# A change to a kernel

A Trainium2 kernel in raw Bass. Each change is traced through the code before it is run; then its result is given, and at the end why.

## The inputs

The reference program's inputs, by name, type and shape:

~~~text
L0_attn_x: float32 [16, 256, 128]
L0_attn_Wqkv: float32 [128, 3072]
L0_attn_Wout: float32 [1024, 128]
L0_attn_bout: float32 [128]
L0_ffn_ln1_w: float32 [128]
L0_ffn_ln2_w: float32 [128]
L0_ffn_wqkv: float32 [192, 128]
L0_ffn_wo: float32 [128, 128]
L0_ffn_gate_w: float32 [8, 128]
L0_ffn_w13: float32 [8, 512, 128]
L0_ffn_w2: float32 [8, 128, 256]
L1_attn_Wq: float32 [128, 1024]
L1_attn_Wk: float32 [128, 1024]
L1_attn_Wv: float32 [128, 1024]
L1_attn_Wg: float32 [128, 1024]
L1_attn_bg: float32 [1024]
L1_attn_Wo: float32 [1024, 128]
L1_attn_ln1_w: float32 [128]
L1_attn_ln1_b: float32 [128]
L1_attn_ln2_w: float32 [128]
L1_attn_ln2_b: float32 [128]
L1_attn_W1: float32 [128, 512]
L1_attn_b1: float32 [512]
L1_attn_W2: float32 [512, 128]
L1_attn_b2: float32 [128]
L1_ffn_Wg: float32 [128, 8]
L1_ffn_bg: float32 [8]
L1_ffn_W1: float32 [8, 128, 512]
L1_ffn_b1: float32 [8, 512]
L1_ffn_W2: float32 [8, 512, 128]
L1_ffn_b2: float32 [8, 128]
~~~

## The kernel

This version passes the check below. Parts that the changes do not touch are left out, as marked.

~~~python
from contextlib import ExitStack
import concourse.bass as bass
import numpy as np
from concourse import mybir
B, N, D = 16, 256, 128
P = 128
NT = N // P
H, DH = 16, 64
NP = H // 2
INNER = H * DH
NHF, NKV, HD = 16, 4, 8
GR = NHF // NKV
E = 8
F0 = 256
F1 = 512
CH = 64
NC = N // CH
V1 = HD + 1
V0 = DH + 1
NEG = -3.0e38
SEGMENTS = [("AB", 1), ("ABC", 1), ("ABCD", B - 2), ("CD", 1), ("D", 1)]
RING = 7
def uses_in_order(stages):
    names = []
    def moe0(e):
        if "B" in stages:
            if e < E:
                names.extend([f"a{e}", f"b{e}"])
            if e:
                names.append(f"y{e - 1}")
    def moe1(e):
        if "D" in stages:
            if e < E:
                names.extend([f"h{e}0", f"h{e}1"])
            if e:
                names.append(f"yy{e - 1}")
    def z_inputs():
        if "C" in stages:
            names.append("zT")
    def z_products(t):
        if "C" in stages:
            names.extend([f"z{t}0", f"z{t}1"])
# ... lines 43 to 75 left out
    if "C" in stages:
# ... lines 77 to 90 left out
        names += [f"s{t}{c}" for t in range(NT) for c in range(2)]
        names += [f"la{j}" for j in range(4)]
        moe0(5)
        names += [f"st{n}{hh}" for n in range(NC - 1) for hh in range(2)]
        names += ["gate1"]
        moe0(6)
        names += [f"o{j}" for j in range(4)]
        names += ["wo1", "ohT"]
        moe0(7)
        names += ["z2T", "b2y", "f0", "f1"]
# ... lines 101 to 120 left out
PLANS, USES = psum_plan()
PER = {
    "A": {"act_chain": 5, "dve_chain": 45, "eg_ready": 1, "ek": 4, "eq": 4, "h2_ready": 1, "k0_part": 3, "k0_ready": 1,
          "lg_ready": 1, "ln0_rstd": 1, "ln0_stat": 1, "ones_ready": 1, "rden_ready": 2, "q0_part": 3, "q0_ready": 1, "rms0_rstd": 1,
          "rms0_stat": 1, "rms2_rstd": 1, "rope_ready": 1, "x_free": 1, "x_ready": 1, "xn_ready": 1, "xr_ready": 1},
    "B": {"dve_chain": 10, "sg_ready": 1},
    "C": {"a_ready": 2, "act_chain": 8, "at3_ready": 2, "cd_ready": 1, "dec_half": 4, "dve_chain": 37, "ez_clamped": 2,
          "gelu_half": 2, "kd_part": 3, "kd_ready": 1, "ks": 4, "ln1_rstd": 1, "ln1_stat": 1, "ln1b_rstd": 1, "ln1b_stat": 1,
          "ln2_rstd": 1, "ln2_stat": 1, "oh_ready": 1, "qd_part": 1, "qd_ready": 1, "qn_part": 3, "qn_ready": 1, "rk_ready": 1,
          "rq_ready": 4, "sq_done": 4, "ssk_ready": 1, "z1_ready": 1, "z2_ready": 1},
    "D": {"dve_chain": 1, "ew0_free": 4, "ew0_ready": 4, "ew1_free": 4, "ew1_ready": 4, "out_ready": 1, "sg1_ready": 1},
}
def in_body(stages, name):
    return sum(PER[s].get(name, 0) for s in stages)
def build(nc, A, out, debug=None):
    dt = mybir.dt
    f32, b16 = dt.float32, dt.bfloat16
    ALU, ACT, AX = mybir.AluOpType, mybir.ActivationFunctionType, mybir.AxisListType
    ctx = ExitStack()
    with ctx:
        def sb(name, shape, d=f32):
            return ctx.enter_context(nc.sbuf_tensor(name, shape, d))
# ... lines 143 to 166 left out
        identb = sb("identb", [P, P], b16)
        cmask = sb("cmask", [P, 3, P], b16)
        dmask = sb("dmask", [P, 8, CH], b16)
        zerob = sb("zerob", [P, 512], b16)
        ones3 = sb("ones3", [3, P], b16)
        samehead = sb("samehead", [P, P])
        iota8 = sb("iota8", [P, E])
# ... lines 174 to 196 left out
        big = sb("big", [P, 2 * INNER + NT * H * V0 + 2 * INNER])
        reg = sb("reg", [P, 12 * 512])
        kvb = sb("kvb", [P, NP, 2 * V0])
        pbd = sb("pbd", [P, NT, 2, NP, P])
        st = sb("st", [P, NC - 1, NP, P])
        cd = sb("cd", [P, NP, NC])
        v9 = sb("v9_s", [P, NT, NKV, 32])
        ones32 = sb("ones32", [P, 32])
# ... lines 205 to 207 left out
        v_tok = big[:, 2 * INNER:2 * INNER + NT * H * V0].rearrange("p (t h v) -> p t h v", t=NT, v=V0)
# ... lines 209 to 224 left out
        kd = reg[:, 0:2048].rearrange("p (t f) -> p t f", t=NT)
        at3 = reg[:, 0:2048].rearrange("p (t h c) -> p t h c", t=NT, h=H)
        el = reg[:, 2048:4096].rearrange("p (a n) -> p a n", a=NP)
        sqT = el
        ks_row = big[:, 2048:4096]
        ks = ks_row.rearrange("p (t f) -> p t f", t=NT)
        kT = reg[:, 4096:6144].rearrange("p (a n) -> p a n", a=NP)
        oT1 = kT
# ... lines 233 to 236 left out
        psum = ctx.enter_context(nc.psum_tensor("psum", [P, 8, 512], f32))
        sems = {}
        def sem(name):
            if name not in sems:
                sems[name] = ctx.enter_context(nc.semaphore(name))
            return sems[name]
# ... lines 243 to 245 left out
        def segment(n, i):
            now.update(n=n, i=i, plan=PLANS[n], stages=SEGMENTS[n][0], count={})
        def rows_before(stage):
            return sum(times for stages, times in SEGMENTS[:now["n"]] if stage in stages)
        def row(stage):
            return now["i"] + rows_before(stage)
        def bank(use):
            return psum[:, now["plan"][use][0], :]
        def given(name, n=1, by=1):
            before = sum(times * in_body(stages, name) for stages, times in SEGMENTS[:now["n"]])
            return sem(name), now["i"] * (in_body(now["stages"], name) * by) + (before + n) * by
        def signals(name):
            now["count"][name] = now["count"].get(name, 0) + 1
            return sem(name), 1
        def chained(name):
            return given(name, now["count"][name])
        def bank_uses(use, more):
            b, n = now["plan"][use]
            return now["i"] * USES[now["n"]][b] + n + more
        def fills(use):
            return sem(f"bank{now['plan'][use][0]}_full"), 1
        def filled(use):
            return sem(f"bank{now['plan'][use][0]}_full"), bank_uses(use, 0)
        def frees(use):
            return sem(f"bank{now['plan'][use][0]}_free"), 1
        def emptied(use):
            return sem(f"bank{now['plan'][use][0]}_free"), bank_uses(use, 0)
        def read_out(use):
            return sem(f"bank{now['plan'][use][0]}_free"), bank_uses(use, 1)
        def checked():
            for name, n in now["count"].items():
                assert n == in_body(now["stages"], name), (now["stages"], name, n)
        def kd_b16(i):
            return reg[0:1, i * 512:(i + 1) * 512].bitcast(b16)
        blk = ctx.enter_context(nc.Block())
        NLOAD, NFIRST = [0], [0]
        @blk.sync
        def _(sp):
            def load_first(dst, src):
                NFIRST[0] += 1
                sp.dma_start(dst, src).then_inc(sem("first_weights"), 16)
            def load(dst, src):
                NLOAD[0] += 1
                sp.dma_start(dst, src).then_inc(sem("weights"), 16)
# ... lines 290 to 324 left out
            def body():
                if "A" in now["stages"] and now["n"]:
                    sp.wait_ge(*given("x_free"))
                    sp.dma_start(x[:, :, :], A["x"][row("A")].rearrange("(t p) d -> p t d", p=P)).then_inc(sem("x_ready"), 16)
                if "D" in now["stages"]:
                    for e in range(E):
                        sp.wait_ge(*given(f"ew{e % 2}_free", e // 2 + 1))
                        sp.dma_start(ew[:, e % 2, :], A["ew"][e]).then_inc(sem(f"ew{e % 2}_ready"), 16)
                    sp.wait_ge(*given("out_ready"))
                    sp.dma_start(out[row("D")].rearrange("(t p) d -> p t d", p=P), y2[:, :, :]).then_inc(sem("stored"), 16)
# ... lines 335 to 343 left out
        @blk.gpsimd
        def _(g):
            g.memset(kvb[:, :, :], 0.0).then_inc(sem("zeros"), 1)
            g.memset(st[:, :, :, :], 0.0).then_inc(sem("zeros"), 1)
            g.memset(pbd[:, :, :, :, :], 0.0).then_inc(sem("zeros"), 1)
            g.memset(zerob[:, :], 0.0).then_inc(sem("zeros"), 1)
            g.memset(v9[:, :, :, :], 0.0).then_inc(sem("zeros"), 1)
            g.memset(ones32[:, :], 1.0).then_inc(sem("zeros"), 1)
            g.memset(mneg[:, :, :], 0.0).then_inc(sem("zeros"), 1)
            def attention1():
                g.wait_ge(*given("cd_ready"))
                for half in range(2):
                    s = slice(4 * half, 4 * half + 4)
                    ins = nc.gpsimd.tensor_tensor(el[:, s, :], el[:, s, :], qt[:, s, :], ALU.mult)
                    ins.then_inc(*signals("qd_ready" if half else "qd_part"))
            def body():
                if "C" in now["stages"]:
                    attention1()
                checked()
            for n, (stages, times) in enumerate(SEGMENTS):
                if times == 1:
                    segment(n, 0)
                    body()
                else:
                    with g.Fori(0, times) as i:
                        segment(n, i)
                        body()
        @blk.tensor
        def _(pe):
            mm = nc.tensor.matmul
            def tr(dst, src, idn=None):
                k = src.shape[0]
                return nc.tensor.transpose(dst, src, ident[0:k, 0:k])
            for b in range(RING):
                pe.sem_inc(sem(f"bank{b}_free"), 1)
            pe.wait_ge(sem("first_weights"), 16 * NFIRST[0])
            pe.wait_ge(sem("zeros"), 7)
            def moe0(e):
                if "B" not in now["stages"]:
                    return
                if e < E:
                    for name, off in (("a", 0), ("b", F0)):
                        pe.wait_ge(*emptied(f"{name}{e}"))
                        for c in range(2):
                            last = mm(bank(f"{name}{e}")[:, c * N:(c + 1) * N], w13T[:, e, off + c * P:off + (c + 1) * P], hT[:, :], start=True, stop=True)
                        last.then_inc(*fills(f"{name}{e}"))
                if e:
                    pe.wait_ge(*read_out(f"b{e - 1}"))
                    pe.wait_ge(*emptied(f"y{e - 1}"))
                    for t in range(NT):
                        for c in range(2):
                            last = mm(bank(f"y{e - 1}")[:, t * P:(t + 1) * P], g0[:, (e - 1) % 2, c, t * P:(t + 1) * P], w2T[:, e - 1, c, :], start=(c == 0), stop=(c == 1))
                    last.then_inc(*fills(f"y{e - 1}"))
# ... lines 397 to 415 left out
            def z_inputs():
                if "C" not in now["stages"]:
                    return
                pe.wait_ge(*given("z1_ready"))
                pe.wait_ge(*emptied("zT"))
                for t in range(NT):
                    tr(bank("zT")[:, t * P:(t + 1) * P], xn1[:, t, :])
                for t in range(NT):
                    last = tr(bank("zT")[:, N + t * P:N + (t + 1) * P], xr1[:, t, :])
                last.then_inc(*fills("zT"))
            def z_products(t):
                if "C" not in now["stages"]:
                    return
                if t == 0:
                    pe.wait_ge(*read_out("zT"))
                for c in range(2):
                    pe.wait_ge(*emptied(f"z{t}{c}"))
                    mm(bank(f"z{t}{c}"), ones3[:, :], bg3[:, c * 512:(c + 1) * 512], start=True, stop=False)
                    mm(bank(f"z{t}{c}"), xT[:, 1, t * P:(t + 1) * P], lqkvg[:, 3 * INNER + c * 512:3 * INNER + (c + 1) * 512],
                       start=False, stop=True).then_inc(*fills(f"z{t}{c}"))
# ... lines 436 to 551 left out
                    pe.sem_inc(sem("tiles_open"), 1)
# ... lines 553 to 583 left out
            def attention1():
# ... lines 585 to 605 left out
                for t in range(NT):
                    for c in range(2):
                        pe.wait_ge(*emptied(f"tk{t}{c}"))
                        mm(bank(f"tk{t}{c}"), zT[:, t * P:(t + 1) * P], lqkvg[:, INNER + c * 512:INNER + (c + 1) * 512],
                           start=True, stop=True).then_inc(*fills(f"tk{t}{c}"))
                moe0(3)
                for t in range(NT):
                    pe.wait_ge(*given("at3_ready", t + 1))
                    for c in range(2):
                        pe.wait_ge(*emptied(f"d{t}{c}"))
                        mm(bank(f"d{t}{c}"), identb[:, :], dmask[:, :, :], start=True, stop=False)
                        mm(bank(f"d{t}{c}"), strict[:, :], at3[:, t, c::2, :], start=False, stop=True).then_inc(*fills(f"d{t}{c}"))
                for t in range(NT):
                    for c in range(2):
                        pe.wait_ge(*emptied(f"te{t}{c}"))
                        mm(bank(f"te{t}{c}"), strict[:, :], a_tok[:, t, c * 512:(c + 1) * 512], start=True, stop=True).then_inc(*fills(f"te{t}{c}"))
                for t in range(NT):
                    for c in range(2):
                        pe.wait_ge(*emptied(f"tv{t}{c}"))
                        mm(bank(f"tv{t}{c}"), zT[:, t * P:(t + 1) * P], lqkvg[:, 2 * INNER + c * 512:2 * INNER + (c + 1) * 512], start=True, stop=True).then_inc(*fills(f"tv{t}{c}"))
                moe0(4)
                pe.wait_ge(*read_out("lk3"))
                pe.wait_ge(*given("qn_ready"))
                for t in range(NT):
                    for c in range(2):
                        pe.wait_ge(*emptied(f"s{t}{c}"))
                        mm(bank(f"s{t}{c}"), identb[:, :], zerob[:, :], start=True, stop=False)
                        for ch in range(2):
                            for pr in range(NP):
                                cc = t * P + ch * CH
                                last = mm(bank(f"s{t}{c}")[ch * CH:(ch + 1) * CH, pr * CH:(pr + 1) * CH],
                                          kT[c * DH:(c + 1) * DH, pr, cc:cc + CH], qt[c * DH:(c + 1) * DH, pr, cc:cc + CH],
                                          start=False, stop=(pr == NP - 1))
                        last.then_inc(*fills(f"s{t}{c}"))
                for j in range(4):
                    pe.wait_ge(*emptied(f"la{j}"))
                    for a in range(2):
# ... lines 643 to 645 left out
                moe0(5)
                pe.wait_ge(*given("kd_ready"))
                pe.wait_ge(*read_out("tv11"))
                for n in range(NC - 1):
                    t, r0 = n // 2, (n % 2) * CH
                    for hh in range(2):
                        pe.wait_ge(*emptied(f"st{n}{hh}"))
                        for a in range(4):
                            pr = 4 * hh + a
                            last = mm(bank(f"st{n}{hh}")[:, a * P:(a + 1) * P], kd[r0:r0 + CH, t, pr * P:(pr + 1) * P],
                                      v_tok[r0:r0 + CH, t, 2 * pr:2 * pr + 2, 0:DH], start=True, stop=True)
                        last.then_inc(*fills(f"st{n}{hh}"))
                pe.wait_ge(*emptied("gate1"))
                for t in range(NT):
                    last = mm(bank("gate1")[:, t * E:(t + 1) * E], x1T[:, t * P:(t + 1) * P], mg[:, :], start=True, stop=True)
                last.then_inc(*fills("gate1"))
                moe0(6)
                pe.wait_ge(*read_out("s11"))
                pe.wait_ge(*given("qd_ready"))
                pe.wait_ge(*read_out("st21"))
                for j in range(4):
                    pe.wait_ge(*emptied(f"o{j}"))
                    mm(bank(f"o{j}"), identb[:, :], zerob[:, :], start=True, stop=False)
                    for a in range(2):
                        for t in range(NT):
                            for c in range(2):
                                pr = 2 * j + a
                                mm(bank(f"o{j}")[c * DH:(c + 1) * DH, a * N + t * P:a * N + (t + 1) * P],
                                   v_tok[:, t, 2 * pr + c, 0:DH], pbd[:, t, c, pr, :], start=False, stop=False)
                    for a in range(2):
                        for n in range(1, NC):
                            pr = 2 * j + a
                            last = mm(bank(f"o{j}")[:, a * N + n * CH:a * N + (n + 1) * CH], st[:, n - 1, pr, :],
                                      el[:, pr, n * CH:(n + 1) * CH], start=False, stop=(a == 1 and n == NC - 1))
                    last.then_inc(*fills(f"o{j}"))
                pe.wait_ge(*read_out("o3"))
                pe.wait_ge(*emptied("wo1"))
                for t in range(NT):
                    for pr in range(NP):
# ... lines 685 to 738 left out
        def _(act):
            af = nc.scalar.activation
            def rstd(name, src, dst, scale, bias):
                act.wait_ge(*given(f"{name}_stat"))
                af(dst, src, ACT.Ln, scale=scale, bias=bias).then_inc(*signals("act_chain"))
                act.wait_ge(*chained("act_chain"))
                af(dst, dst, ACT.Exp, scale=-0.5).then_inc(*signals(f"{name}_rstd"))
# ... lines 746 to 748 left out
            def moe0(e):
                if "B" not in now["stages"]:
                    return
                if e < E:
                    act.wait_ge(*filled(f"a{e}"))
                    if e >= 2:
                        act.wait_ge(*filled(f"y{e - 2}"))
                    af(g0[:, e % 2, :, :], bank(f"a{e}").rearrange("p (c n) -> p c n", c=2), ACT.Silu).then_inc(*frees(f"a{e}"))
                else:
                    act.wait_ge(*read_out(f"y{E - 1}"))
                    af(sg[:, :, :], acc0[:, :, :], ACT.Silu).then_inc(*signals("sg_ready"))
                act.preload_act_table_set("natural_log_exp_and_others")
# ... lines 761 to 777 left out
            def norms1():
                if "C" not in now["stages"]:
                    return
                rstd("ln1", small[:, 1:4:2], small[:, 4:6], 1.0, eps)
                rstd("ln1b", small[:, 1:4:2], small[:, 4:6], 1.0, eps)
            def z_products(t):
                if "C" not in now["stages"]:
                    return
                for c in range(2):
                    act.wait_ge(*filled(f"z{t}{c}"))
                    af(a_tok[:, t, c * 512:(c + 1) * 512], bank(f"z{t}{c}"), ACT.Exp, scale=-1.0).then_inc(*frees(f"z{t}{c}"))
# ... lines 789 to 837 left out
            def attention1():
# ... lines 839 to 846 left out
                for j in range(4):
                    act.wait_ge(*filled(f"lq{j}"))
                    src = bank(f"lq{j}").rearrange("p (a n) -> p a n", a=2)
                    af(sqT[:, 2 * j:2 * j + 2, :], src, ACT.Square).then_inc(*signals("sq_done"))
                    af(qt[:, 2 * j:2 * j + 2, :], src, ACT.Copy).then_inc(*frees(f"lq{j}"))
                for j in range(4):
                    act.wait_ge(*filled(f"lk{j}"))
                    af(kT[:, 2 * j:2 * j + 2, :], bank(f"lk{j}").rearrange("p (a n) -> p a n", a=2), ACT.Copy).then_inc(*frees(f"lk{j}"))
                for t in range(NT):
                    act.wait_ge(*given("ez_clamped", t + 1))
                    af(a_tok[:, t, :], a_tok[:, t, :], ACT.Ln, bias=1.0).then_inc(*signals("a_ready"))
                for j in range(4):
                    sj = sqT[:, 2 * j:2 * j + 2, :]
                    act.wait_ge(*read_out(f"nq{j}"))
                    af(sj, sj, ACT.Ln, scale=1e6).then_inc(*signals("act_chain"))
                    act.wait_ge(*chained("act_chain"))
                    af(sj, sj, ACT.Exp, scale=-0.5).then_inc(*signals("rq_ready"))
                for t in range(NT):
                    for c in range(2):
                        act.wait_ge(*filled(f"tk{t}{c}"))
                        af(ks[:, t, c * 512:(c + 1) * 512], bank(f"tk{t}{c}"), ACT.Square).then_inc(*signals("ks"))
                moe0(3)
                act.wait_ge(*given("ssk_ready"))
                af(small[:, 96:128], small[:, 96:128], ACT.Ln, scale=1e6).then_inc(*signals("act_chain"))
                act.wait_ge(*chained("act_chain"))
                af(small[:, 96:128], small[:, 96:128], ACT.Exp, scale=-0.5).then_inc(*signals("rk_ready"))
                for t in range(NT):
                    for c in range(2):
                        act.wait_ge(*filled(f"d{t}{c}"))
                        for ch in range(2):
                            rows = slice(ch * CH, (ch + 1) * CH)
                            src = bank(f"d{t}{c}")[rows, :].rearrange("p (a n) -> p a n", a=NP)
                            ins = af(pbd[rows, t, c, :, ch * CH:(ch + 1) * CH], src, ACT.Exp, scale=-1.0 / DH)
                            if ch == 0:
                                ins.then_inc(*signals("dec_half"))
                        ins.then_inc(*frees(f"d{t}{c}"))
                for t in range(NT):
                    for c in range(2):
                        act.wait_ge(*filled(f"te{t}{c}"))
                        af(kd[:, t, c * 512:(c + 1) * 512], bank(f"te{t}{c}"), ACT.Exp, scale=-1.0).then_inc(*frees(f"te{t}{c}"))
                moe0(4)
                for j in range(4):
                    act.wait_ge(*filled(f"la{j}"))
                    af(el[:, 2 * j:2 * j + 2, :], bank(f"la{j}").rearrange("p (a n) -> p a n", a=2), ACT.Exp, scale=-1.0).then_inc(*frees(f"la{j}"))
                moe0(5)
                moe0(6)
                for j in range(4):
                    act.wait_ge(*filled(f"o{j}"))
                    af(oT1[:, 2 * j:2 * j + 2, :], bank(f"o{j}").rearrange("p (a n) -> p a n", a=2), ACT.Copy).then_inc(*frees(f"o{j}"))
                moe0(7)
                rstd("ln2", small[:, 1:4:2], small[:, 4:6], 1.0, eps)
                for j in range(2):
                    act.wait_ge(*filled(f"f{j}"))
                    for a in range(2):
                        c = 2 * j + a
                        ins = af(g1[:, c, :], bank(f"f{j}")[:, a * N:(a + 1) * N], ACT.Gelu, bias=cols[:, 4 + c:5 + c])
                        if a == 0:
                            ins.then_inc(*signals("gelu_half"))
                    ins.then_inc(*frees(f"f{j}"))
                act.preload_act_table_set("natural_log_exp_and_others")
# ... lines 907 to 930 left out
        def _(dve):
            v = nc.vector
            def carry():
                v.memset(small[:, 511:512], 0.0)
            def stats(src, name):
                for t in range(NT):
                    v.bn_stats(small[:, 16 + 6 * t:22 + 6 * t], src[:, t, :]).then_inc(*signals("dve_chain"))
                    dve.wait_ge(*chained("dve_chain"))
                    if t == NT - 1:
                        carry()
                for t in range(NT):
                    ins = v.bn_aggr(small[:, 2 * t:2 * t + 2], small[:, 16 + 6 * t:22 + 6 * t])
                ins.then_inc(*signals(f"{name}_stat"))
                dve.wait_ge(*given(f"{name}_stat"))
            def normed(dst, src, name, ready=None):
                stats(src, name)
                dve.wait_ge(*given(f"{name}_rstd"))
                for t in range(NT):
                    ins = v.tensor_scalar(dst[:, t, :], src[:, t, :], small[:, 2 * t:2 * t + 1], small[:, 4 + t:5 + t], ALU.subtract, ALU.mult)
                    if t == NT - 1 and ready:
                        ins.then_inc(*signals(ready))
                    else:
                        ins.then_inc(*signals("dve_chain"))
                        dve.wait_ge(*chained("dve_chain"))
            def tok(ap):
                return ap.rearrange("p (t d) -> p t d", t=NT)
            dve.wait_ge(sem("bg_loaded"), 16)
            ch0 = [0]
            def step(ins):
                ch0[0] += 1
                ins.then_inc(sem("setup_chain"), 1)
                dve.wait_ge(sem("setup_chain"), ch0[0])
# ... lines 963 to 967 left out
            v.tensor_copy(kd_b16(2), rest).then_inc(sem("bg_split"), 1)
            dve.wait_ge(sem("bg3_ready"), 48)
            dve.wait_ge(sem("first_weights"), 16 * NFIRST[0])
            dve.wait_ge(sem("zeros"), 7)
            dve.sem_inc(sem("x_free"), 1)
            dve.sem_inc(sem("ew0_free"), 1)
            dve.sem_inc(sem("ew1_free"), 1)
# ... lines 975 to 980 left out
            def moe0(e):
                if "B" not in now["stages"]:
                    return
                if e < E:
                    dve.wait_ge(*filled(f"b{e}"))
                    dve.wait_ge(*read_out(f"a{e}"))
                    gs = g0[:, e % 2, :, :]
                    v.tensor_tensor(gs, gs, bank(f"b{e}").rearrange("p (c n) -> p c n", c=2), ALU.mult).then_inc(*frees(f"b{e}"))
                if e:
                    dve.wait_ge(*filled(f"y{e - 1}"))
                    for t in range(NT):
                        ins = v.scalar_tensor_tensor(out=acc0[:, t, :], in0=bank(f"y{e - 1}")[:, t * P:(t + 1) * P], scalar=gw[:, t, e - 1:e],
                                                     in1=(x2 if e == 1 else acc0)[:, t, :], op0=ALU.mult, op1=ALU.add)
                        if t == 0:
                            ins.then_inc(*signals("dve_chain"))
                            dve.wait_ge(*chained("dve_chain"))
                    ins.then_inc(*frees(f"y{e - 1}"))
                    dve.wait_ge(*read_out(f"y{e - 1}"))
                if e == E:
                    dve.wait_ge(*given("sg_ready"))
                    v.tensor_tensor(x1[:, :, :], s0[:, :, :], sg[:, :, :], ALU.mult).then_inc(*signals("dve_chain"))
                    dve.wait_ge(*chained("dve_chain"))
                    v.tensor_tensor(x1[:, :, :], x1[:, :, :], x_keep[:, :, :], ALU.add).then_inc(*signals("dve_chain"))
                    dve.wait_ge(*chained("dve_chain"))
            def moe1(e):
# ... lines 1006 to 1018 left out
                    v.tensor_tensor(y2[:, :, :], y2[:, :, :], sg[:, :, :], ALU.mult).then_inc(*signals("dve_chain"))
                    dve.wait_ge(*chained("dve_chain"))
                    v.tensor_tensor(y2[:, :, :], y2[:, :, :], x1_keep[:, :, :], ALU.add).then_inc(*signals("out_ready"))
            def norms1():
                if "C" not in now["stages"]:
                    return
                normed(xn1, x1, "ln1")
                normed(xr1, xn1, "ln1b", "z1_ready")
            def z_inputs():
                if "C" not in now["stages"]:
                    return
                dve.wait_ge(*filled("zT"))
                v.tensor_copy(x1T[:, :], bank("zT")[:, 0:N]).then_inc(*signals("dve_chain"))
                dve.wait_ge(*chained("dve_chain"))
                v.tensor_scalar(xT[:, 1, :], bank("zT")[:, N:2 * N], cols[:, 2:3], cols[:, 40:41], ALU.mult, ALU.add).then_inc(*frees("zT"))
# ... lines 1034 to 1038 left out
                    v.scalar_tensor_tensor(out=xr[:, t, :], in0=xn[:, t, :], scalar=1.0, in1=xn[:, t, :], op0=ALU.mult, op1=ALU.mult).then_inc(*signals("dve_chain"))
# ... lines 1040 to 1086 left out
                v.scalar_tensor_tensor(out=kr[:, :], in0=kr[:, :], scalar=cols[:, 43:44], in1=krs, op0=ALU.add, op1=ALU.add).then_inc(*signals("dve_chain"))
# ... lines 1088 to 1106 left out
                        v.tensor_scalar(den, nm[:, :, :, DH], 1e-6, None, ALU.add).then_inc(*signals("dve_chain"))
# ... lines 1108 to 1167 left out
                v.tensor_copy(idf, idx8[:, :, :]).then_inc(*signals("dve_chain"))
# ... lines 1169 to 1171 left out
                    v.tensor_tensor(oh[:, k, :, :], io, idf[:, :, k:k + 1].to_broadcast([P, NT, E]), ALU.is_equal).then_inc(*signals("dve_chain"))
                    dve.wait_ge(*chained("dve_chain"))
                v.tensor_tensor(oh[:, 0, :, :], oh[:, 0, :, :], oh[:, 1, :, :], ALU.add).then_inc(*signals("dve_chain"))
                dve.wait_ge(*chained("dve_chain"))
                dve.wait_ge(*given("eg_ready"))
                v.tensor_tensor(gw, small[:, 32:48].rearrange("p (t e) -> p t e", t=NT), oh[:, 0, :, :], ALU.mult).then_inc(*signals("dve_chain"))
                dve.wait_ge(*chained("dve_chain"))
                v.tensor_reduce(small[:, 56:58], gw, AX.X, ALU.add).then_inc(*signals("dve_chain"))
# ... lines 1180 to 1182 left out
                v.tensor_tensor(gw, gw, small[:, 56:58].rearrange("p (t o) -> p t o", o=1).to_broadcast([P, NT, E]), ALU.mult).then_inc(*signals("dve_chain"))
                dve.wait_ge(*chained("dve_chain"))
            def attention1():
# ... lines 1186 to 1189 left out
                v.tensor_copy(x1_keep[:, :, :], x1[:, :, :]).then_inc(*signals("dve_chain"))
# ... lines 1191 to 1197 left out
                    v.tensor_scalar(a_tok[:, t, :], a_tok[:, t, :], 999999.0, None, ALU.min).then_inc(*signals("ez_clamped"))
# ... lines 1199 to 1201 left out
                for t in range(NT):
                    dve.wait_ge(*given("a_ready", t + 1))
                    am = small[:, 272 + t * H:272 + (t + 1) * H]
                    v.tensor_reduce(am, a_tok[:, t, :].rearrange("p (h d) -> p h d", d=DH), AX.X, ALU.add).then_inc(*signals("dve_chain"))
                    dve.wait_ge(*chained("dve_chain"))
                    v.tensor_tensor(at3[:, t, :, :], am.rearrange("p (h o) -> p h o", o=1).to_broadcast([P, H, CH]),
                                         tri64[:, :].rearrange("p (o c) -> p o c", o=1).to_broadcast([P, H, CH]), ALU.mult).then_inc(*signals("at3_ready"))
                for t in range(NT):
                    for c in range(2):
                        dve.wait_ge(*filled(f"tk{t}{c}"))
                        dve.wait_ge(*given("ks", 2 * t + c + 1))
                        v.tensor_copy(k_tok[:, t, c * 512:(c + 1) * 512], bank(f"tk{t}{c}")).then_inc(*frees(f"tk{t}{c}"))
                v.tensor_reduce(small[:, 96:128], ks_row.rearrange("p (h d) -> p h d", d=DH), AX.X, ALU.add).then_inc(*signals("dve_chain"))
                dve.wait_ge(*chained("dve_chain"))
                v.tensor_scalar(small[:, 96:128], small[:, 96:128], 1e-24, None, ALU.max).then_inc(*signals("ssk_ready"))
                moe0(3)
                for j in range(4):
                    dve.wait_ge(*given("rq_ready", j + 1))
                    s = slice(2 * j, 2 * j + 2)
                    ins = v.scalar_tensor_tensor(out=qt[:, s, :], in0=sqT[:, s, :], scalar=1e3, in1=qt[:, s, :], op0=ALU.mult, op1=ALU.mult)
                    ins.then_inc(*signals("qn_ready" if j == 3 else "qn_part"))
                dve.wait_ge(*given("rk_ready"))
                for t in range(NT):
                    for c in range(2):
                        dve.wait_ge(*filled(f"tv{t}{c}"))
                        rb = small[:, 96 + t * H + 8 * c:96 + t * H + 8 * c + 8].rearrange("p (h o) -> p h o", o=1).to_broadcast([P, 8, DH])
                        v.scalar_tensor_tensor(out=v_tok[:, t, 8 * c:8 * c + 8, 0:DH], in0=bank(f"tv{t}{c}").rearrange("p (h d) -> p h d", d=DH),
                                                    scalar=1e3, in1=rb, op0=ALU.mult, op1=ALU.mult).then_inc(*frees(f"tv{t}{c}"))
                for t in range(NT):
                    for c in range(2):
                        dve.wait_ge(*read_out(f"te{t}{c}"))
                        s = slice(c * 512, (c + 1) * 512)
                        ins = v.tensor_tensor(kd[:, t, s], kd[:, t, s], k_tok[:, t, s], ALU.mult)
                        ins.then_inc(*signals("kd_ready" if 2 * t + c == 3 else "kd_part"))
                moe0(4)
                for t in range(NT):
                    for c in range(2):
                        dve.wait_ge(*filled(f"s{t}{c}"))
                        dve.wait_ge(*read_out(f"d{t}{c}"))
                        for ch in range(2):
                            rows = slice(ch * CH, (ch + 1) * CH)
                            w = pbd[rows, t, c, :, ch * CH:(ch + 1) * CH]
                            ins = v.tensor_tensor(w, bank(f"s{t}{c}")[rows, :].rearrange("p (a n) -> p a n", a=NP), w, ALU.mult)
                            if ch == 0:
                                ins.then_inc(*signals("dve_chain"))
                                dve.wait_ge(*chained("dve_chain"))
                        ins.then_inc(*frees(f"s{t}{c}"))
                dve.wait_ge(*read_out("la3"))
                v.tensor_copy(cd[:, :, :], el[:, :, CH - 1::CH]).then_inc(*signals("cd_ready"))
                dve.wait_ge(*given("cd_ready"))
                moe0(5)
                for n in range(NC - 1):
                    for hh in range(2):
                        dve.wait_ge(*filled(f"st{n}{hh}"))
                        ps = slice(4 * hh, 4 * hh + 4)
                        for c in range(2):
                            rows = slice(c * DH, (c + 1) * DH)
                            src = bank(f"st{n}{hh}").rearrange("p (a n) -> p a n", a=4)[rows, :, rows]
                            dst = st[rows, n, ps, rows]
                            if n == 0:
                                ins = v.tensor_copy(dst, src)
                            else:
                                v.tensor_tensor(dst, st[rows, n - 1, ps, rows], cd[rows, ps, n:n + 1].to_broadcast([DH, 4, DH]), ALU.mult).then_inc(*signals("dve_chain"))
                                dve.wait_ge(*chained("dve_chain"))
                                ins = v.tensor_tensor(dst, dst, src, ALU.add)
                            if c == 0:
                                ins.then_inc(*signals("dve_chain"))
                                dve.wait_ge(*chained("dve_chain"))
                        ins.then_inc(*frees(f"st{n}{hh}"))
                        dve.wait_ge(*read_out(f"st{n}{hh}"))
                dve.wait_ge(*filled("gate1"))
                v.tensor_tensor(lg, bank("gate1")[:, 0:NT * E].rearrange("p (t e) -> p t e", t=NT),
                                     bgb[:, :].rearrange("p (o e) -> p o e", o=1).to_broadcast([P, NT, E]), ALU.add).then_inc(*frees("gate1"))
                dve.wait_ge(*read_out("gate1"))
                carry()
# ... lines 1277 to 1285 left out
                v.tensor_copy(idf, idx8[:, :, :]).then_inc(*signals("dve_chain"))
                dve.wait_ge(*chained("dve_chain"))
                v.tensor_tensor(oh1, io, idf[:, :, 0:1].to_broadcast([P, NT, E]), ALU.is_equal).then_inc(*signals("oh_ready"))
                moe0(6)
                dve.wait_ge(sem("stored"), 16 * row("C") + 16)
                dve.wait_ge(*filled("wo1"))
                v.tensor_tensor(y2[:, :, :], xn1[:, :, :], tok(bank("wo1")[:, 0:N]), ALU.add).then_inc(*frees("wo1"))
                dve.wait_ge(*read_out("wo1"))
                dve.wait_ge(*filled("ohT"))
# ... lines 1295 to 1297 left out
                dve.wait_ge(*filled("z2T"))
                v.tensor_scalar(xT[:, 1, :], bank("z2T")[:, 0:N], cols[:, 3:4], cols[:, 41:42], ALU.mult, ALU.add).then_inc(*frees("z2T"))
                dve.wait_ge(*filled("b2y"))
                v.tensor_copy(acc1[:, :, :], tok(bank("b2y")[:, 0:N])).then_inc(*frees("b2y"))
                dve.wait_ge(*read_out("b2y"))
                b2bb = b2b[:, :].rearrange("p (o d) -> p o d", o=1).to_broadcast([P, NT, D])
                v.tensor_tensor(y2[:, :, :], y2[:, :, :], b2bb, ALU.add).then_inc(*signals("dve_chain"))
                dve.wait_ge(*chained("dve_chain"))
                moe0(8)
# ... lines 1307 to 1330 left out
SHAPES = {}
def kernel(**inputs):
    import concourse.bacc as bacc
    from concourse.bass_utils import run_bass_kernel_spmd
    I = {k: np.asarray(v) for k, v in inputs.items()}
    ca = np.ascontiguousarray
    bf = mybir.dt.np(mybir.dt.bfloat16)
    def split_k(w):
        return ca(w.reshape(-1, P, w.shape[-1]).transpose(1, 0, 2))
# ... lines 1340 to 1369 left out
    same = (r[:, None] // CH) == (r[None, :] // CH)
# ... lines 1371 to 1374 left out
    dmask = np.tile(np.where(np.arange(CH)[None, :] < (r % CH)[:, None], -NEG, 0)[:, None, :], (1, 8, 1))
    arrays = {
# ... lines 1377 to 1388 left out
        "iota8": np.tile(np.arange(E, dtype=np.float32), (P, 1)),
# ... lines 1390 to 1392 left out
    A = {n: nc.dram_tensor(f"in_{n}", a.shape, mybir.dt.from_np(a.dtype), kind="ExternalInput").ap() for n, a in arrays.items()}
    out = nc.dram_tensor("out", (B, N, D), mybir.dt.float32, kind="ExternalOutput").ap()
# ... lines 1395 to 1398 left out
~~~

## The check

Each version is built for the chip and then run in the instruction-level simulator with its race detector on. The run must end, and the outputs must be finite and agree with the reference within bounds. A version can fail by a data race, a semaphore race, a deadlock, NaN or inf, wrong values, a read of memory that it has not written, or a refusal by the build. The simulator fills memory that was never written with NaN and refuses most reads of bytes that still belong to an earlier tile.

## Change 1, to the kernel above

~~~diff
--- before.py
+++ after.py
@@ -91,10 +91,10 @@
         names += [f"s{t}{c}" for t in range(NT) for c in range(2)]
         names += [f"la{j}" for j in range(4)]
         moe0(5)
-        names += [f"st{n}{hh}" for n in range(NC - 1) for hh in range(2)]
+        names += [f"st{n}" for n in range(NC - 1)]
         names += ["gate1"]
         moe0(6)
-        names += [f"o{j}" for j in range(4)]
+        names += [f"o{ch}{hh}" for hh in range(2) for ch in range(2)]
         names += ["wo1", "ohT"]
         moe0(7)
         names += ["z2T", "b2y", "f0", "f1"]
@@ -124,7 +124,7 @@
           "lg_ready": 1, "ln0_rstd": 1, "ln0_stat": 1, "ones_ready": 1, "rden_ready": 2, "q0_part": 3, "q0_ready": 1, "rms0_rstd": 1,
           "rms0_stat": 1, "rms2_rstd": 1, "rope_ready": 1, "x_free": 1, "x_ready": 1, "xn_ready": 1, "xr_ready": 1},
     "B": {"dve_chain": 10, "sg_ready": 1},
-    "C": {"a_ready": 2, "act_chain": 8, "at3_ready": 2, "cd_ready": 1, "dec_half": 4, "dve_chain": 37, "ez_clamped": 2,
+    "C": {"a_ready": 2, "act_chain": 8, "at3_ready": 2, "cd_ready": 1, "dve_chain": 21, "ez_clamped": 2,
           "gelu_half": 2, "kd_part": 3, "kd_ready": 1, "ks": 4, "ln1_rstd": 1, "ln1_stat": 1, "ln1b_rstd": 1, "ln1b_stat": 1,
           "ln2_rstd": 1, "ln2_stat": 1, "oh_ready": 1, "qd_part": 1, "qd_ready": 1, "qn_part": 3, "qn_ready": 1, "rk_ready": 1,
           "rq_ready": 4, "sq_done": 4, "ssk_ready": 1, "z1_ready": 1, "z2_ready": 1},
@@ -167,7 +167,6 @@
         identb = sb("identb", [P, P], b16)
         cmask = sb("cmask", [P, 3, P], b16)
         dmask = sb("dmask", [P, 8, CH], b16)
-        zerob = sb("zerob", [P, 512], b16)
         ones3 = sb("ones3", [3, P], b16)
         samehead = sb("samehead", [P, P])
         iota8 = sb("iota8", [P, E])
@@ -197,8 +196,8 @@
         big = sb("big", [P, 2 * INNER + NT * H * V0 + 2 * INNER])
         reg = sb("reg", [P, 12 * 512])
         kvb = sb("kvb", [P, NP, 2 * V0])
-        pbd = sb("pbd", [P, NT, 2, NP, P])
-        st = sb("st", [P, NC - 1, NP, P])
+        pbd = sb("pbd", [P, NT, 2, NP, CH])
+        st = sb("st", [P, NC - 1, NP, DH])
         cd = sb("cd", [P, NP, NC])
         v9 = sb("v9_s", [P, NT, NKV, 32])
         ones32 = sb("ones32", [P, 32])
@@ -344,9 +343,6 @@
         @blk.gpsimd
         def _(g):
             g.memset(kvb[:, :, :], 0.0).then_inc(sem("zeros"), 1)
-            g.memset(st[:, :, :, :], 0.0).then_inc(sem("zeros"), 1)
-            g.memset(pbd[:, :, :, :, :], 0.0).then_inc(sem("zeros"), 1)
-            g.memset(zerob[:, :], 0.0).then_inc(sem("zeros"), 1)
             g.memset(v9[:, :, :, :], 0.0).then_inc(sem("zeros"), 1)
             g.memset(ones32[:, :], 1.0).then_inc(sem("zeros"), 1)
             g.memset(mneg[:, :, :], 0.0).then_inc(sem("zeros"), 1)
@@ -377,7 +373,7 @@
             for b in range(RING):
                 pe.sem_inc(sem(f"bank{b}_free"), 1)
             pe.wait_ge(sem("first_weights"), 16 * NFIRST[0])
-            pe.wait_ge(sem("zeros"), 7)
+            pe.wait_ge(sem("zeros"), 4)
             def moe0(e):
                 if "B" not in now["stages"]:
                     return
@@ -629,14 +625,16 @@
                 for t in range(NT):
                     for c in range(2):
                         pe.wait_ge(*emptied(f"s{t}{c}"))
-                        mm(bank(f"s{t}{c}"), identb[:, :], zerob[:, :], start=True, stop=False)
+                    pe.sem_inc(sem("tiles_open"), 1)
+                    for pr in range(NP):
                         for ch in range(2):
-                            for pr in range(NP):
-                                cc = t * P + ch * CH
+                            cc = t * P + ch * CH
+                            for c in range(2):
                                 last = mm(bank(f"s{t}{c}")[ch * CH:(ch + 1) * CH, pr * CH:(pr + 1) * CH],
                                           kT[c * DH:(c + 1) * DH, pr, cc:cc + CH], qt[c * DH:(c + 1) * DH, pr, cc:cc + CH],
-                                          start=False, stop=(pr == NP - 1))
-                        last.then_inc(*fills(f"s{t}{c}"))
+                                          start=True, stop=True)
+                                if pr == NP - 1 and ch == 1:
+                                    last.then_inc(*fills(f"s{t}{c}"))
                 for j in range(4):
                     pe.wait_ge(*emptied(f"la{j}"))
                     for a in range(2):
@@ -646,39 +644,49 @@
                 moe0(5)
                 pe.wait_ge(*given("kd_ready"))
                 pe.wait_ge(*read_out("tv11"))
-                for n in range(NC - 1):
-                    t, r0 = n // 2, (n % 2) * CH
-                    for hh in range(2):
-                        pe.wait_ge(*emptied(f"st{n}{hh}"))
-                        for a in range(4):
-                            pr = 4 * hh + a
-                            last = mm(bank(f"st{n}{hh}")[:, a * P:(a + 1) * P], kd[r0:r0 + CH, t, pr * P:(pr + 1) * P],
-                                      v_tok[r0:r0 + CH, t, 2 * pr:2 * pr + 2, 0:DH], start=True, stop=True)
-                        last.then_inc(*fills(f"st{n}{hh}"))
+                for chunks in ((0, 1), (2,)):
+                    for n in chunks:
+                        pe.wait_ge(*emptied(f"st{n}"))
+                    pe.sem_inc(sem("tiles_open"), 1)
+                    for hd in range(H):
+                        pr, c = hd // 2, hd % 2
+                        for n in chunks:
+                            t, r0 = n // 2, (n % 2) * CH
+                            last = mm(bank(f"st{n}")[c * DH:(c + 1) * DH, pr * DH:(pr + 1) * DH], kd[r0:r0 + CH, t, hd * DH:(hd + 1) * DH],
+                                      v_tok[r0:r0 + CH, t, hd, 0:DH], start=True, stop=True)
+                            if hd == H - 1:
+                                last.then_inc(*fills(f"st{n}"))
                 pe.wait_ge(*emptied("gate1"))
                 for t in range(NT):
                     last = mm(bank("gate1")[:, t * E:(t + 1) * E], x1T[:, t * P:(t + 1) * P], mg[:, :], start=True, stop=True)
                 last.then_inc(*fills("gate1"))
                 moe0(6)
                 pe.wait_ge(*read_out("s11"))
+                for hh in range(2):
+                    for ch in range(2):
+                        pe.wait_ge(*emptied(f"o{ch}{hh}"))
+                    pe.sem_inc(sem("tiles_open"), 1)
+                    for a in range(4):
+                        for t in range(NT):
+                            for ch in range(2):
+                                rows, cols_out = slice(ch * CH, (ch + 1) * CH), slice((2 * a + t) * CH, (2 * a + t + 1) * CH)
+                                for c in range(2):
+                                    mm(bank(f"o{ch}{hh}")[c * DH:(c + 1) * DH, cols_out], v_tok[rows, t, 2 * (4 * hh + a) + c, 0:DH],
+                                       pbd[rows, t, c, 4 * hh + a, :], start=(a == 0 and t == 0), stop=False)
                 pe.wait_ge(*given("qd_ready"))
-                pe.wait_ge(*read_out("st21"))
-                for j in range(4):
-                    pe.wait_ge(*emptied(f"o{j}"))
-                    mm(bank(f"o{j}"), identb[:, :], zerob[:, :], start=True, stop=False)
-                    for a in range(2):
-                        for t in range(NT):
+                pe.wait_ge(*read_out("st2"))
+                pe.sem_inc(sem("tiles_open"), 1)
+                for flip in range(2):
+                    for a in range(4):
+                        for n in (2, 1, 3):
+                            t, ch = n // 2, n % 2
                             for c in range(2):
-                                pr = 2 * j + a
-                                mm(bank(f"o{j}")[c * DH:(c + 1) * DH, a * N + t * P:a * N + (t + 1) * P],
-                                   v_tok[:, t, 2 * pr + c, 0:DH], pbd[:, t, c, pr, :], start=False, stop=False)
-                    for a in range(2):
-                        for n in range(1, NC):
-                            pr = 2 * j + a
-                            last = mm(bank(f"o{j}")[:, a * N + n * CH:a * N + (n + 1) * CH], st[:, n - 1, pr, :],
-                                      el[:, pr, n * CH:(n + 1) * CH], start=False, stop=(a == 1 and n == NC - 1))
-                    last.then_inc(*fills(f"o{j}"))
-                pe.wait_ge(*read_out("o3"))
+                                hh, rows = c ^ flip, slice(c * DH, (c + 1) * DH)
+                                last = mm(bank(f"o{ch}{hh}")[rows, (2 * a + t) * CH:(2 * a + t + 1) * CH], st[rows, n - 1, 4 * hh + a, :],
+                                          el[rows, 4 * hh + a, n * CH:(n + 1) * CH], start=False, stop=(a == 3 and n >= 2))
+                                if flip == 1 and a == 3 and n >= 2:
+                                    last.then_inc(*fills(f"o{ch}{hh}"))
+                pe.wait_ge(*read_out("o11"))
                 pe.wait_ge(*emptied("wo1"))
                 for t in range(NT):
                     for pr in range(NP):
@@ -873,13 +881,7 @@
                 for t in range(NT):
                     for c in range(2):
                         act.wait_ge(*filled(f"d{t}{c}"))
-                        for ch in range(2):
-                            rows = slice(ch * CH, (ch + 1) * CH)
-                            src = bank(f"d{t}{c}")[rows, :].rearrange("p (a n) -> p a n", a=NP)
-                            ins = af(pbd[rows, t, c, :, ch * CH:(ch + 1) * CH], src, ACT.Exp, scale=-1.0 / DH)
-                            if ch == 0:
-                                ins.then_inc(*signals("dec_half"))
-                        ins.then_inc(*frees(f"d{t}{c}"))
+                        af(pbd[:, t, c, :, :], bank(f"d{t}{c}").rearrange("p (a n) -> p a n", a=NP), ACT.Exp, scale=-1.0 / DH).then_inc(*frees(f"d{t}{c}"))
                 for t in range(NT):
                     for c in range(2):
                         act.wait_ge(*filled(f"te{t}{c}"))
@@ -890,9 +892,10 @@
                     af(el[:, 2 * j:2 * j + 2, :], bank(f"la{j}").rearrange("p (a n) -> p a n", a=2), ACT.Exp, scale=-1.0).then_inc(*frees(f"la{j}"))
                 moe0(5)
                 moe0(6)
-                for j in range(4):
-                    act.wait_ge(*filled(f"o{j}"))
-                    af(oT1[:, 2 * j:2 * j + 2, :], bank(f"o{j}").rearrange("p (a n) -> p a n", a=2), ACT.Copy).then_inc(*frees(f"o{j}"))
+                for ch, hh in ((0, 0), (0, 1), (1, 0), (1, 1)):
+                    act.wait_ge(*filled(f"o{ch}{hh}"))
+                    dst = oT1[:, 4 * hh:4 * hh + 4, :].rearrange("p a (t c n) -> p a t c n", t=NT, c=2)[:, :, :, ch, :]
+                    af(dst, bank(f"o{ch}{hh}").rearrange("p (a t n) -> p a t n", a=4, t=NT), ACT.Copy).then_inc(*frees(f"o{ch}{hh}"))
                 moe0(7)
                 rstd("ln2", small[:, 1:4:2], small[:, 4:6], 1.0, eps)
                 for j in range(2):
@@ -968,7 +971,7 @@
             v.tensor_copy(kd_b16(2), rest).then_inc(sem("bg_split"), 1)
             dve.wait_ge(sem("bg3_ready"), 48)
             dve.wait_ge(sem("first_weights"), 16 * NFIRST[0])
-            dve.wait_ge(sem("zeros"), 7)
+            dve.wait_ge(sem("zeros"), 4)
             dve.sem_inc(sem("x_free"), 1)
             dve.sem_inc(sem("ew0_free"), 1)
             dve.sem_inc(sem("ew1_free"), 1)
@@ -1238,37 +1241,22 @@
                     for c in range(2):
                         dve.wait_ge(*filled(f"s{t}{c}"))
                         dve.wait_ge(*read_out(f"d{t}{c}"))
-                        for ch in range(2):
-                            rows = slice(ch * CH, (ch + 1) * CH)
-                            w = pbd[rows, t, c, :, ch * CH:(ch + 1) * CH]
-                            ins = v.tensor_tensor(w, bank(f"s{t}{c}")[rows, :].rearrange("p (a n) -> p a n", a=NP), w, ALU.mult)
-                            if ch == 0:
-                                ins.then_inc(*signals("dve_chain"))
-                                dve.wait_ge(*chained("dve_chain"))
-                        ins.then_inc(*frees(f"s{t}{c}"))
+                        w = pbd[:, t, c, :, :]
+                        v.tensor_tensor(w, bank(f"s{t}{c}").rearrange("p (a n) -> p a n", a=NP), w, ALU.mult).then_inc(*frees(f"s{t}{c}"))
                 dve.wait_ge(*read_out("la3"))
                 v.tensor_copy(cd[:, :, :], el[:, :, CH - 1::CH]).then_inc(*signals("cd_ready"))
                 dve.wait_ge(*given("cd_ready"))
                 moe0(5)
                 for n in range(NC - 1):
-                    for hh in range(2):
-                        dve.wait_ge(*filled(f"st{n}{hh}"))
-                        ps = slice(4 * hh, 4 * hh + 4)
-                        for c in range(2):
-                            rows = slice(c * DH, (c + 1) * DH)
-                            src = bank(f"st{n}{hh}").rearrange("p (a n) -> p a n", a=4)[rows, :, rows]
-                            dst = st[rows, n, ps, rows]
-                            if n == 0:
-                                ins = v.tensor_copy(dst, src)
-                            else:
-                                v.tensor_tensor(dst, st[rows, n - 1, ps, rows], cd[rows, ps, n:n + 1].to_broadcast([DH, 4, DH]), ALU.mult).then_inc(*signals("dve_chain"))
-                                dve.wait_ge(*chained("dve_chain"))
-                                ins = v.tensor_tensor(dst, dst, src, ALU.add)
-                            if c == 0:
-                                ins.then_inc(*signals("dve_chain"))
-                                dve.wait_ge(*chained("dve_chain"))
-                        ins.then_inc(*frees(f"st{n}{hh}"))
-                        dve.wait_ge(*read_out(f"st{n}{hh}"))
+                    dve.wait_ge(*filled(f"st{n}"))
+                    src = bank(f"st{n}").rearrange("p (a n) -> p a n", a=NP)
+                    if n == 0:
+                        v.tensor_copy(st[:, 0, :, :], src).then_inc(*frees("st0"))
+                    else:
+                        v.tensor_tensor(st[:, n, :, :], st[:, n - 1, :, :], cd[:, :, n:n + 1].to_broadcast([P, NP, DH]), ALU.mult).then_inc(*signals("dve_chain"))
+                        dve.wait_ge(*chained("dve_chain"))
+                        v.tensor_tensor(st[:, n, :, :], st[:, n, :, :], src, ALU.add).then_inc(*frees(f"st{n}"))
+                    dve.wait_ge(*read_out(f"st{n}"))
                 dve.wait_ge(*filled("gate1"))
                 v.tensor_tensor(lg, bank("gate1")[:, 0:NT * E].rearrange("p (t e) -> p t e", t=NT),
                                      bgb[:, :].rearrange("p (o e) -> p o e", o=1).to_broadcast([P, NT, E]), ALU.add).then_inc(*frees("gate1"))
~~~

### Trace

1. The diff in order.
 - `uses_in_order`: six `st{n}{hh}` uses become three `st{n}`, and `o{j}` becomes `o00, o10, o01, o11`.
 - `PER["C"]`: `dec_half` goes, `dve_chain` 37 → 21.
 - `zerob` goes; `pbd` last dim P → CH; `st` last dim P → DH.
 - Gpsimd drops three memsets; `zeros` waits 7 → 4 on PE and DVE.
 - PE `s`: no zero matmul, loops pr/ch/c, every matmul `start=True`.
 - PE `st`: 64x64 products per head, chunks (0,1) then (2,).
 - PE `o`: intra part by row half ch, inter part by row half c with `flip`.
 - ACT: one Exp per `d` bank; `o` copied in ch/hh order through a 4-D view.
 - DVE: whole-height multiplies for `pbd`, whole-height `st` recurrence.

2. Counts. Removed from `dve_chain`: 4 in the `s` block; in `st`, n=0 gives 2, and n=1,2 give 2·(2+1)=6 each, so 14. Added: one each for n=1,2. 37−18+2=21, as written. `dec_half` has no remaining printed signal. The memsets left are kvb, v9, ones32, mneg: 4. Any use of `zerob` or wait on 7 in left-out lines cannot be judged. The counts close.

3. Do the removed memsets leave unwritten bytes? `pbd[:, t, c, :, :]` is 8·64=512 columns, and `d{t}{c}` is filled over 512 columns and 128 partitions by the `identb`/`dmask` matmul. One Exp per (t,c) covers all of `pbd`. `st[:, 0]` is copied from bank `st0`: c=0,1 times pr=0..7 covers partitions 0..127 and columns 0..511. `st[:, 1]` and `st[:, 2]` are written whole before the add. No gap.

4. `s` bank contents. For t=0, pr=0, ch=0: c=0 writes `s00`[0:64, 0:64] from rows 0:64, c=1 writes `s01`[0:64, 0:64] from rows 64:128. At ch=1 the output is partitions 64:128. At pr=7 columns are 448:512. Each block is a complete product, so `start=True` clearing the bank's bits loses nothing: the Trainium skill's PSUM page says the bits are cleared, not the data. Fills come at pr=7, ch=1 for each c, after all blocks of that bank. One increment per bank.

5. Can two row tiles meet in one bank in `s` or `st`? In `s`, row tile c goes only to `s{t}{c}`; ch merely selects column tiles. In `st`, the rows are r0=(n%2)·64: n=0 row tile 0 into `st0`, n=1 row tile 1 into `st1`, n=2 row tile 0 into `st2`. Each bank sees one row tile. For hd=15 the output is [64:128, 448:512] with `kd` columns 960:1024 and `v_tok` head 15. Matches the old diagonal blocks, and the fill sits at hd=15.

6. `o` intra part. hh=0, a=0, t=0, ch=0: c=0 writes `o00`[0:64, 0:64], c=1 [64:128, 0:64], both `start=True`, each clearing its own two quadrants. ch=1 does so in `o10`. Next, t=1 has start False on columns 64:128: bits clear, so overwrite and set. Last, a=3,t=1 reaches columns 448:512. Does a late start erase a partial sum? Both starts precede every other write to their quadrants, so no. Contraction over rows ch of `pbd` equals the old block-diagonal product.

7. `o` inter part. flip=0, a=0, n=2: t=1, ch=0; c=0 adds `st[0:64,1,0]`·`el[0:64,0,128:192]` to `o00`[0:64, 64:128]; c=1 uses pair 4 and adds to `o01`[64:128, 64:128]. n=1 goes to ch=1, column block 0; n=3 to ch=1, block 1. flip=1 gives the other half of each bank. Every (bank, c, a) with n≥1 is met once; n=0 has no carried state. The bits are set from step 6, so it accumulates. Fills at flip=1, a=3: n=2 gives `o01`, `o00`; n=3 gives `o11`, `o10`. After n=2 only ch=1 banks are written, and each bank is filled once.

8. Do row tiles collide in the `o` banks? Intra: row tile ch into `o{ch}{hh}`, distinct. Inter within a flip: row tile c into hh=c^flip, distinct. Intra to inter: row tile 0 last wrote `o01`[64:128]; then row tile 1 wrote `o11` twice, and its next product on array tile (1,1), into `o01`, follows its own previous one, behind two waits. At the flip: row tile 1 last wrote `o11` at n=3; then come `o01`, `o00`, and only at n=1 does row tile 0 write `o11`. The order (2,1,3) leaves a pair of matmuls between, and the halves are different quadrants. The Trainium skill's TensorE page says matmuls start and end in program order, but small different-tile matmuls overlap; here each array tile must first work through its own intervening matmul. No overlap is shown, though this is the narrowest place.

9. Data waits on PE. `st` keeps `kd_ready` and `read_out("tv11")`. Intra `o` reads `pbd` and `v_tok`: `read_out("s11")` is the last DVE multiply, `tv11` came earlier. Inter reads `el` and `st`: `qd_ready` and `read_out("st2")` stand before it. `s` keeps `lk3` and `qn_ready`. Covered.

10. Does taking banks in groups deadlock? PE waits for `o01` and `o11` before the inter part. Their earlier tenants, if assignment follows the list round seven banks (`psum_plan` is left out), are around `st2` and `gate1`, freed by DVE without needing any `o`. `qd_ready` depends on `cd_ready` alone beyond that, reached before the `st` loop. For `s`, tenants would be `tv` uses, freed before DVE's `moe0(4)`. For `st0..2` they would be `la0..2`, freed by ACT before its `moe0(5)`. No cycle in printed lines. The `names` order equals PE's acquire order.

11. ACT. `dst` is `oT1[:, 4hh:4hh+4]` split t,c,n with c=ch: [P,4,2,64], strides 256,128,1; source columns (2a+t)·64. Token index t·128+ch·64+n is unchanged for `wo1`. Last read is `o11`, which is the one PE waits for through `read_out("o11")`; the ScalarE queue is strict FIFO. `oT1` aliases `kT`, whose last reader is the `s` products, completed before any `o` fill. All legal.

12. DVE. `w` reads pbd after `filled(s)` and `read_out(d)`. For `st`, n=1: multiply `st[:,0]` by `cd[:,:,1:2]` broadcast to [P,8,64], chained wait, then add bank `st1` (one PSUM input), free, wait. n=2 is the same, reading `st[:,1]` after `read_out("st1")`. Across iterations, rewriting `st` follows `filled("st0")`, which PE issues after the previous `o` matmuls. `pbd` is similarly behind `filled(d)`.

13. Weighing: no printed line gives a certain fault. The riskiest new access is the flip change in the `o` banks, closed by `for n in (2, 1, 3)` with `hh = c ^ flip`. The next risk is the group flags, closed by `start=(a == 0 and t == 0)` once per half bank. Forecast: the version passes, with some residue for the tile transitions and left-out names.

Verdict before the run: it passes the check (chance of passing: 80 in 100).

### Result

The version failed with a data race.

~~~text
PsumBankConflict: PSUM bank conflict (core 0): PE WRITE(psum) and the earlier PE WRITE(psum) both use PSUM bank 0, partitions 64-95, and nothing orders them: the earlier instruction is PE instruction #760 and engine PE is only synchronized with PE instructions through #690. PSUM collision: two Tensor Engine matmuls from different row tiles (stationary operands at SBUF partitions 0 and 64, tiling mode 64x64) write the same PSUM bank quadrant (partitions 64-127 and 64-127) without ordering. The PE array runs different row tiles of one tiling mode concurrently; on trn2 this is NRT error 1004 (PSUM_COLLISION) at 4 or more fp32 columns per matmul and silently wrong sums at 1-2 columns.
Prior Instruction I-1335 :  PE Matmult out=[dt.float32@psum_set+262592:[[4096, 64], [1, 64]]] in=[dt.float32@pbd_set+1984:[[2048, 64], [1, 64]], dt.float32@big_set+4063:[[6176, 64], [1, 64]]] start_tensor_calc=False stop_tensor_calc=False tile_size=(64, 64) tile_position=(0, 64) 
Current Instruction I-1342 :  PE Matmult out=[dt.float32@psum_set+262208:[[4096, 64], [1, 64]]] in=[dt.float32@reg_set+396416:[[6144, 64], [1, 64]], dt.float32@st_set+99072:[[1536, 64], [1, 64]]] start_tensor_calc=False stop_tensor_calc=False tile_size=(64, 64) tile_position=(64, 64) 
~~~

## Trying a fix

The earlier write, at tile (0, 64), takes `pbd` offset 1984: t=1, c=1, pair 7, rows 0:64. It is the last product of `o01`[64:128], columns 448:512. The current write, at tile (64, 64), takes `st` from partition 64, n=2, pair 4, and adds to `o01`[64:128], columns 64:128. Step 8 cleared this pair by intervening matmuls and two waits. But `qd_ready` and `read_out("st2")` cover only work before the intra part, so #760 stays unordered. The change set it off by choosing the row tile by ch in the intra part and by c in the inter part. `o10`[0:64] has the same slip. A repair can make the inter part wait for completed intra products. One semaphore on the last of them covers every bank, because matmuls complete in program order.

~~~diff
--- before.py
+++ after.py
@@ -126,5 +126,5 @@
     "B": {"dve_chain": 10, "sg_ready": 1},
     "C": {"a_ready": 2, "act_chain": 8, "at3_ready": 2, "cd_ready": 1, "dve_chain": 21, "ez_clamped": 2,
-          "gelu_half": 2, "kd_part": 3, "kd_ready": 1, "ks": 4, "ln1_rstd": 1, "ln1_stat": 1, "ln1b_rstd": 1, "ln1b_stat": 1,
+          "gelu_half": 2, "intra_done": 1, "kd_part": 3, "kd_ready": 1, "ks": 4, "ln1_rstd": 1, "ln1_stat": 1, "ln1b_rstd": 1, "ln1b_stat": 1,
           "ln2_rstd": 1, "ln2_stat": 1, "oh_ready": 1, "qd_part": 1, "qd_ready": 1, "qn_part": 3, "qn_ready": 1, "rk_ready": 1,
           "rq_ready": 4, "sq_done": 4, "ssk_ready": 1, "z1_ready": 1, "z2_ready": 1},
@@ -672,6 +672,8 @@
                                 rows, cols_out = slice(ch * CH, (ch + 1) * CH), slice((2 * a + t) * CH, (2 * a + t + 1) * CH)
                                 for c in range(2):
-                                    mm(bank(f"o{ch}{hh}")[c * DH:(c + 1) * DH, cols_out], v_tok[rows, t, 2 * (4 * hh + a) + c, 0:DH],
-                                       pbd[rows, t, c, 4 * hh + a, :], start=(a == 0 and t == 0), stop=False)
+                                    last = mm(bank(f"o{ch}{hh}")[c * DH:(c + 1) * DH, cols_out], v_tok[rows, t, 2 * (4 * hh + a) + c, 0:DH],
+                                              pbd[rows, t, c, 4 * hh + a, :], start=(a == 0 and t == 0), stop=False)
+                last.then_inc(*signals("intra_done"))
+                pe.wait_ge(*given("intra_done"))
                 pe.wait_ge(*given("qd_ready"))
                 pe.wait_ge(*read_out("st2"))
~~~

The increment sits on the last intra matmul and PE waits for it before any inter product, so all four `o` banks change row tile behind a completed write. Within the inter part each quadrant sees only row tile c, also across `flip`. The count is one per C body, added to `PER`. The wait needs only earlier PE work, so no cycle arises. What remains is a checker that orders row tiles per whole bank at the flip, or a fault hidden by this one. Chance of passing: 86 in 100.

The patched version passed the check.

The pass confirms that one semaphore raised by the last intra matmul orders the intra products before the inter products. That cures the row-tile change in all four `o` banks, of which the cause names two; `o00`[64:128] and `o11`[0:64] change too. The PE overlap at this boundary is given up, also for quadrants that keep their row tile. The patched version was not run on a chip.

## Why change 1 failed

The deciding rule is in the message and in the Trainium skill's PSUM page: different row tiles of one tiling mode must not write one bank quadrant unordered. `sem_inc(sem("tiles_open"), 1)` waits for nothing, so it supplies no order either. Before the change every `o` product took its stationary operand over all 128 partitions, so no quadrant passed between two row tiles.

On a chip the page measures error 1004 at 4 or more columns, and each product here has 64. The TensorE page's in-order completion and the intervening product on tile (64, 64) may keep this pair apart. Not run, so harm is unclear.

The trace in hindsight. Step 8 visited the exact pair and closed it wrongly: "follows its own previous one, behind two waits". It let an intervening matmul on the same array tile, and waits on other work, count as ordering. `qd_ready` comes from Pool after `cd_ready`, and `read_out("st2")` follows the `st2` products, issued before the intra loop. The check accepts only a wait that follows from completion of the intra matmuls, or an explicit drain.

Comparing `rows` from ch with `rows` from c, for `o01` partitions 64 to 127, would have shown the change of row tile with no wait on the writer.

Step 13 ranked the flip as the riskiest place. It is not: inside the inter part row tile c always writes partitions of half c, so flip never gives one quadrant to two row tiles, and the patched version passes with no wait there. In step 2 the count of 21 for `dve_chain` holds.

To carry over. When matmuls are split into row tiles, list for each bank quadrant the row tile of every writer in each phase; where it changes between matmuls of one tiling mode, require a wait that follows from the completion of the earlier matmuls, directly or through another engine that waited for them, or an explicit drain, and do not count program order, intervening matmuls or waits on work that does not depend on them.
